# A change to a kernel

A Trainium2 kernel in raw Bass. Each change is traced through the code before it is run; then its result is given, and at the end why.

## The inputs

The reference program's inputs, by name, type and shape:

~~~text
x: float32 [32, 32, 128]
itok_B_0_63: int32 [32]
itok_B_0_2: int32 [32]
itok_B_0_7: int32 [32]
L0_cond_W: float32 [64, 128, 128]
L0_cond_b: float32 [64, 128]
L1_cond_W1: float32 [128, 32]
L1_cond_b1: float32 [32]
L1_cond_v: float32 [32]
L2_cond_weight: float32 [8, 128, 128]
L2_cond_bias: float32 [8, 128]
L3_cond_wi: float32 [512, 128]
L3_cond_wo: float32 [128, 512]
L3_cond_common_wi_a: float32 [16, 128]
L3_cond_common_wi_b: float32 [512, 16]
L3_cond_common_wo_a: float32 [16, 512]
L3_cond_common_wo_b: float32 [128, 16]
L3_cond_experts_wi_a: float32 [8, 16, 128]
L3_cond_experts_wi_b: float32 [8, 512, 16]
L3_cond_experts_wo_a: float32 [8, 16, 512]
L3_cond_experts_wo_b: float32 [8, 128, 16]
~~~

## The kernel

This version passes the check below. Parts that the changes do not touch are left out, as marked.

~~~python
from contextlib import ExitStack
import concourse.bass as bass
from concourse import mybir
F32 = mybir.dt.float32
F32R = mybir.dt.float32r
I32 = mybir.dt.int32
BF16 = mybir.dt.bfloat16
ALU = mybir.AluOpType
ACT = mybir.ActivationFunctionType
AX_X = mybir.AxisListType.X
P = 128
ALPHA = 2.0
NEG_INF = -1e30
CONSTS = (("ident", P), ("quad", P), ("dist", 32), ("own", 32), ("krow", 1), ("prow", 1))
def build_program(nc, x, ids, consts, W0, bias, w1, W2_t, wi_side, wo_side, common, out):
    B, S, D = x.shape
    NCAT = W0.shape[0]
    A = w1.shape[1] - 2
    E = W2_t.shape[1]
    R = common.shape[0]
    F = common.shape[1] // 2 - D
    Q = P // S
    NT = B // Q
    NG = NT // 2
    GB = 2 * Q
    HT = NT // 2
    HB = B // 2
    HN = HT * P
    NC = F // P
    assert D == P and S == 32 and A == 32 and E * R == P and HN == 512 and NT == 8 and NC == 4
    KB = NCAT + E
    CAT, TYPE, EXPERT = (slice(n * B, n * B + B) for n in range(3))
    PG = 3
    SG = GB - PG
    with ExitStack() as ctx:
        def sb(name, shape, dt=F32):
            return ctx.enter_context(nc.sbuf_tensor(name, shape, dt))
        def sem(name):
            return ctx.enter_context(nc.semaphore(name))
        bank = [ctx.enter_context(nc.psum_tensor(f"bank{i}", [P, 512], F32)) for i in range(8)]
        MIX0 = [bank[2], bank[3], bank[7], bank[5]]
        MIX = [bank[2], bank[3], bank[3], bank[2]]
        MIX2 = [bank[2], bank[3], bank[3], bank[2]]
        TURN1 = [bank[0], bank[1], bank[0], bank[1]]
        TURN = [bank[0], bank[1], bank[0], bank[1]]
        LOW2, OUT = bank[3], bank[4]
        RING = [bank[6], bank[7], bank[5]]
        consts_sb = sb("consts_sb", [P, sum(n for _, n in CONSTS)])
        cols, at = {}, 0
        for name, n in CONSTS:
            cols[name] = consts_sb[:, at:at + n]
            at += n
        ident = cols["ident"]
        quad = cols["quad"].rearrange("p (q s) -> p q s", q=Q)
        dist, own = cols["dist"], cols["own"]
        krow, prow = cols["krow"], cols["prow"]
        ids_sb = sb("ids_sb", [P, 3 * B], I32)
        ids_f = sb("ids_f", [P, 3 * B])
        oh_idf = sb("oh_idf", [KB, B])
        onehot = sb("onehot", [KB, NT, Q, S])
# ... lines 61 to 71 left out
        ex_mask = sb("ex_mask", [P, B])
        warm = sb("warm", [1, 1])
        busy = sb("busy", [P, 512], BF16)
        bias_rows = sb("bias_rows", [KB, 2 * D])
        w0_sb = sb("w0_sb", [P, B, D])
        w1_sb = sb("w1_sb", [P, A + 2])
        v_blocks = sb("v_blocks", [P, Q, S])
        w2_t = sb("w2_t", [P, E, D])
        w2_sel = sb("w2_sel", [P, B, D])
# ... lines 81 to 94 left out
        x1_t = sb("x1_t", [P, NT, P])
# ... lines 96 to 105 left out
        x2_t = sb("x2_t", [P, NT, P])
# ... lines 107 to 116 left out
        x_in = [sem(f"x_in{h}") for h in range(2)]
        w0_in = [sem(f"w0_in{g}") for g in range(NG)]
        w0_in_pool = [sem(f"w0_in_pool{g}") for g in range(NG)]
        ids_in, consts_in, w1_in, w2_in, bias_in, wi_in, wo_in, common_in = (sem(n) for n in (
            "ids_in", "consts_in", "w1_in", "w2_in", "bias_in", "wi_in", "wo_in", "common_in"))
        out_done = sem("out_done")
        w2_sel_pool = sem("w2_sel_pool")
        x0_turned, x1_turned, x2_turned, x3_turned = (sem(f"x{k}_turned") for k in range(4))
# ... lines 125 to 129 left out
        x0_t_ready, x1_t_ready, x2_t_ready, x3_hi_ready = (sem(n) for n in (
            "x0_t_ready", "x1_t_ready", "x2_t_ready", "x3_hi_ready"))
        warm_done, w2_sel_act, x0_t_ready_act, attn_ready, exp_ready = (sem(n) for n in (
            "warm_done", "w2_sel_act", "x0_t_ready_act", "attn_ready", "exp_ready"))
        hi_ready = {w: sem(w + "_hi_ready") for w in wide}
        low_hi_ready, hid_hi_ready, low2_hi_ready, mlp_copied = (sem(n) for n in (
            "low_hi_ready", "hid_hi_ready", "low2_hi_ready", "mlp_copied"))
# ... lines 137 to 139 left out
        mask_ready, cnt_step, cnt_ready, v_ready, wi_summed, wo_summed = (sem(n) for n in (
            "mask_ready", "cnt_step", "cnt_ready", "v_ready", "wi_summed", "wo_summed"))
# ... lines 142 to 144 left out
        probs_ready, den_ready, rden_ready, x2_ready, x3_ready, x3_lo_ready = (sem(n) for n in (
            "probs_ready", "den_ready", "rden_ready", "x2_ready", "x3_ready", "x3_lo_ready"))
        hid_used = sem("hid_used")
        low_m, low_lo_ready, hid_lo_ready, low2_m, low2_lo_ready, out_ready = (sem(n) for n in (
            "low_m", "low_lo_ready", "hid_lo_ready", "low2_m", "low2_lo_ready", "out_ready"))
        def tiles(g):
            return slice(2 * g, 2 * g + 2)
        def group_bank(b, w=P):
            return b[:, 0:2 * w].rearrange("p (t n) -> p t n", t=2)
        x_tok = x.rearrange("b s d -> (b s) d").rearrange("(t p) d -> p t d", p=P)
        out_tok = out.rearrange("b s d -> (b s) d").rearrange("(t p) d -> p t d", p=P)
        def gather_w0(eng, regs, b_first, landed):
            for k, reg in enumerate(regs):
                cat = eng.snap(reg, min_val=0, max_val=NCAT - 1)
                eng.dma_start(w0_sb[:, b_first + k, :], W0[bass.ds(cat, 1), :, :].rearrange("o d h -> (o d) h"))\
                   .then_inc(landed, 16)
        block = ctx.enter_context(nc.Block())
        @block.sync
        def _(sp):
            regs = [[sp.alloc_register(f"sp_cat{g}_{k}") for k in range(SG)] for g in range(2)]
            sp.load(regs[0], ids[0:1, 0:SG])
            gather_w0(sp, regs[0], 0, w0_in[0])
            sp.dma_start(w1_sb[:, :], w1).then_inc(w1_in, 16)
            for g in range(1, NG):
                sp.wait_ge(ids_in, 16)
                sp.load(regs[g % 2], ids_sb[0:1, GB * g:GB * g + SG])
                gather_w0(sp, regs[g % 2], GB * g, w0_in[g])
                if g == 1:
                    sp.dma_start(common_sb[:, :], common).then_inc(common_in, 16)
                    sp.dma_start(w2_t[:, :, :], W2_t).then_inc(w2_in, 16)
                    sp.dma_start(x0[:, HT:NT, :], x_tok[:, HT:NT, :]).then_inc(x_in[1], 16)
                    sp.dma_start(wi_side_sb[:, :], wi_side).then_inc(wi_in, 16)
            sp.dma_start(wo_side_sb[:, :], wo_side).then_inc(wo_in, 16)
            for h in range(2):
                for k in range(2):
                    g = 2 * h + k
                    sp.wait_ge(out_ready, g + 1)
                    sp.dma_start(out_tok[:, tiles(g), :], out_sb[:, tiles(g), :]).then_inc(out_done, 16)
            sp.wait_ge(out_done, 16 * NG)
        @block.gpsimd
        def _(pool):
            regs = [[pool.alloc_register(f"pool_cat{g}_{k}") for k in range(PG)] for g in range(2)]
            pool.load(regs[0], ids[0:1, SG:GB])
            gather_w0(pool, regs[0], SG, w0_in_pool[0])
            pool.wait_ge(ids_in, 16)
            for g in range(1, NG):
                pool.load(regs[g % 2], ids_sb[0:1, GB * g + SG:GB * g + GB])
                gather_w0(pool, regs[g % 2], GB * g + SG, w0_in_pool[g])
            ex_regs = [[pool.alloc_register(f"pool_ex{g}_{k}") for k in range(GB)] for g in range(2)]
            def select_w2(g):
                pool.load(ex_regs[g % 2], ids_sb[0:1, 2 * B + GB * g:2 * B + GB * g + GB])
                for k, reg in enumerate(ex_regs[g % 2], GB * g):
                    e = pool.snap(reg, min_val=0, max_val=E - 1)
                    pool.tensor_copy(w2_sel[:, k, :], w2_t[:, bass.ds(e, 1), :].rearrange("p o n -> p (o n)"))\
                        .then_inc(w2_sel_pool, 1)
            def weight_low(w):
                pool.wait_ge(hi_ready[w], 1)
                pool.tensor_tensor(split[w][1][:, :], wide[w], split[w][0][:, :].bitcast(F32), ALU.subtract)\
                    .then_inc(lo_ready[w], 1)
            pool.wait_ge(w2_in, 16)
            select_w2(1)
            weight_low("wi")
            weight_low("ewi_b")
            select_w2(2)
            weight_low("ewo_a")
            select_w2(3)
            weight_low("wo")
        @block.tensor
        def _(pe):
            def turn_x(src, g, b, done):
                for k in range(2):
                    mm = pe.transpose(b[:, k * P:k * P + P], src[:, 2 * g + k, 0:D], ident)
                mm.then_inc(done, 1)
            def keep_busy(n, b):
                for _ in range(n):
                    pe.matmul(b[:, :], busy[:, 0:P], busy[:, :], start=True, stop=True, skip_group_check=True)
            def turn_x0(h):
                pe.wait_ge(x_in[h], 16)
                for k in range(HT):
                    mm = pe.transpose(bank[5][:, k * P:k * P + P], x0[:, HT * h + k, :], ident)
                mm.then_inc(x0_turned, 1)
            def add_bias(g, b, k):
                for t in range(2):
                    pe.matmul(b[:, t * D:t * D + D], onehot[:, 2 * g + t, :, :].rearrange("k q s -> k (q s)"),
                              bias_rows[:, k * D:k * D + D], start=t == 0, stop=False, skip_group_check=True)
            def rows_times(src_t, w, b, g, done):
                for k in range(2):
                    for q in range(Q):
                        t = 2 * g + k
                        mm = pe.matmul(b[q * S:q * S + S, k * D:k * D + D], src_t[:, t, q * S:q * S + S],
                                       w[:, Q * t + q, :], start=False, stop=True, skip_group_check=True)
                mm.then_inc(done, 1)
            def layer0(g):
                pe.wait_ge(w0_in[g], 16 * SG)
                pe.wait_ge(w0_in_pool[g], 16 * PG)
                pe.wait_ge((x0_t_ready, x0_t_ready_act)[g // 2], 1)
                rows_times(x0_t, w0_sb, MIX0[g], g, l0_done)
            def turn_x1(g):
                pe.wait_ge(x1_ready, g + 1)
                turn_x(x1, g, TURN1[g], x1_turned)
            def attn_product(g):
                pe.wait_ge(x1_t_ready, g + 1)
                for q in range(Q):
                    mm = pe.matmul(MIX[g][q * S:q * S + S, 0:2 * S].rearrange("p (t l) -> p t l", t=2),
                                   w1_sb[:, 0:A], x1_t[:, tiles(g), q * S:q * S + S], start=True, stop=True)
                mm.then_inc(attn_in, 1)
            def score_product(g):
                pe.wait_ge(attn_ready, g + 1)
                pe.wait_ge(v_ready, 1)
                for q in range(Q):
                    mm = pe.matmul(MIX[g][q * S:q * S + S, 0:2 * S].rearrange("p (t l) -> p t l", t=2),
                                   v_blocks[:, q, :], attn[:, tiles(g), :], start=True, stop=True)
                mm.then_inc(scores_done, 1)
            def pool_rows(g):
                pe.wait_ge(probs_ready, g + 1)
                pe.wait_ge(ones_ready, 1)
                for k in range(2):
                    mm = pe.matmul(MIX[g][:, 256 * k:256 * k + D + 1],
                                   probs_b[:, 2 * g + k, :, :].rearrange("p q j -> p (q j)"),
                                   x1[:, 2 * g + k, 0:D + 1], start=True, stop=True)
                mm.then_inc(pooled, 1)
            def turn_x2(g):
                pe.wait_ge(x2_ready, 2 * (g + 1))
                turn_x(x2, g, TURN[g], x2_turned)
            def layer2(g):
                pe.wait_ge(x2_t_ready, g + 1)
                if g == 0:
                    pe.wait_ge(w2_sel_act, GB)
                else:
                    pe.wait_ge(w2_sel_pool, GB * g)
                rows_times(x2_t, w2_sel, MIX2[g], g, l2_done)
            def turn_x3(g):
                pe.wait_ge(x3_ready, g + 1)
                turn_x(x3, g, TURN[g], x3_turned)
            def three(acc, w, col, hi, lo, first, last):
                w_hi, w_lo = split[w]
                c = slice(col * P, col * P + P)
# ... lines 282 to 284 left out
            def ring(h, k):
                return RING[(5 * h + k) % 3][:, :]
            def half(a, h):
                return a[:, HN * h:HN * h + HN]
# ... lines 289 to 294 left out
            def low_rank(h):
                wait_ring(h, 0)
                pe.wait_ge(x3_hi_ready, 2 * (h + 1))
                pe.wait_ge(x3_lo_ready, 2 * (h + 1))
                three(ring(h, 0), "small", 0, half(x3_hi, h), half(x3_lo, h), True, True).then_inc(low_done, 1)
            def hidden_dense(h, c):
                wait_ring(h, c + 1)
                three(ring(h, c + 1), "wi", c, half(x3_hi, h), half(x3_lo, h), True, False)
            def hidden_low(h, c):
                if c == 0:
                    pe.wait_ge(low_hi_ready, h + 1)
                    pe.wait_ge(low_lo_ready, h + 1)
                three(ring(h, c + 1), "ewi_b", c, low_hi[0][h][:, :], low_lo[0][h][:, :], False, True)\
                    .then_inc(hid_done, 1)
            def out_low(h, c):
                pe.wait_ge(hid_hi_ready, 4 * h + c + 1)
                pe.wait_ge(hid_lo_ready, 4 * h + c + 1)
                if c == 0 and h == 1:
                    pe.wait_ge(low2_m, 1)
                mm = three(LOW2[:, :], "ewo_a", c, hid_hi[c][:, :], hid_lo[c][:, :], c == 0, c == NC - 1)
                if c == NC - 1:
                    mm.then_inc(low2_done, 1)
            def out_dense(h, c):
                if c == 0 and h == 1:
                    pe.wait_ge(mlp_copied, 2)
                mm = three(OUT[:, :], "wo", c, hid_hi[c][:, :], hid_lo[c][:, :], c == 0, False)
                mm.then_inc(hid_used, 1)
# ... lines 322 to 326 left out
            def turn_mlp(h):
                pe.wait_ge(x3_lo_ready, NG)
                for g in (2 * h, 2 * h + 1):
                    pe.wait_ge(mlp_copied, g + 1)
                    if h == 1:
                        pe.wait_ge(out_ready, g - 1)
                    for k in range(2):
                        t = 2 * (g % 2) + k
                        mm = pe.transpose(TURN[g][:, k * P:k * P + P], mlp_t[h][:, t * P:t * P + P], ident)
                    mm.then_inc(mlp_turned, 1)
# ... lines 337 to 340 left out
            def common_wo(c):
                mm = pe.matmul(bank[4][:, c * P:c * P + P], cwo_a[:, c * P:c * P + P], cwo_b, start=True, stop=True)
                if c == NC - 1:
                    mm.then_inc(wo_common, 1)
            pe.wait_ge(busy_ready, 1)
            keep_busy(8, bank[0])
            pe.wait_ge(consts_in, 16)
            turn_x0(0)
            pe.wait_ge(onehot_ready, 1)
            pe.wait_ge(bias_in, 16)
            add_bias(0, MIX0[0], 0)
            add_bias(1, MIX0[1], 0)
            keep_busy(3, bank[0])
            layer0(0)
            keep_busy(2, bank[1])
            turn_x1(0)
            keep_busy(1, bank[1])
            pe.wait_ge(w1_in, 16)
            attn_product(0)
            keep_busy(2, bank[1])
            layer0(1)
            score_product(0)
            keep_busy(1, bank[0])
# ... lines 364 to 373 left out
            pe.wait_ge(onehot_ready, 2)
            add_bias(2, MIX0[2], 0)
            turn_x0(1)
            for c in range(NC):
                common_wo(c)
            pool_rows(1)
            turn_x2(0)
            pe.wait_ge(x0_t_ready_act, 1)
            add_bias(3, MIX0[3], 0)
            pe.wait_ge(x2_ready, 2)
            add_bias(0, MIX2[0], 1)
            layer2(0)
            turn_x2(1)
            add_bias(1, MIX2[1], 1)
            turn_x3(0)
            layer2(1)
            layer0(2)
            turn_x3(1)
            layer0(3)
            pe.wait_ge(x3_lo_ready, 1)
            turn_x1(2)
            pe.wait_ge(hi_ready["small"], 1)
            pe.wait_ge(lo_ready["small"], 1)
            low_rank(0)
            pe.wait_ge(x3_ready, 2)
            attn_product(2)
            pe.wait_ge(hi_ready["wi"], 1)
            pe.wait_ge(lo_ready["wi"], 1)
            hidden_dense(0, 0)
            score_product(2)
            pe.wait_ge(x1_ready, 4)
            hidden_dense(0, 1)
            pe.wait_ge(x3_lo_ready, 2)
            turn_x1(3)
            hidden_dense(0, 2)
            attn_product(3)
            pe.wait_ge(hi_ready["ewi_b"], 1)
            pe.wait_ge(lo_ready["ewi_b"], 1)
            hidden_low(0, 0)
            pool_rows(2)
            hidden_low(0, 1)
            score_product(3)
            hidden_low(0, 2)
            turn_x2(2)
            hidden_dense(0, 3)
            add_bias(2, MIX2[2], 1)
            layer2(2)
            hidden_low(0, 3)
            turn_x3(2)
            pe.wait_ge(x3_ready, 3)
            pe.wait_ge(hi_ready["ewo_a"], 1)
            pe.wait_ge(lo_ready["ewo_a"], 1)
            out_low(0, 0)
            pool_rows(3)
            out_low(0, 1)
            out_low(0, 2)
            out_low(0, 3)
            turn_x2(3)
            add_bias(3, MIX2[3], 1)
            pe.wait_ge(hi_ready["wo"], 1)
            pe.wait_ge(lo_ready["wo"], 1)
            out_dense(0, 0)
            layer2(3)
            out_dense(0, 1)
            turn_x3(3)
            out_dense(0, 2)
            out_dense(0, 3)
            low_rank(1)
# ... lines 442 to 457 left out
            turn_mlp(1)
        @block.scalar
        def _(act):
            regs = [act.alloc_register(f"act_ex{k}") for k in range(GB)]
            def copy_turned(dst, b, g, col, turned, ready):
                act.wait_ge(turned, g + 1)
                act.copy(dst[:, tiles(g), :].rearrange("p t n -> p (t n)"), b[:, col:col + 2 * P]).then_inc(ready, 1)
            def select_w2(g):
                for k in range(GB):
                    e = act.snap(regs[GB * g + k], min_val=0, max_val=E - 1)
                    act.copy(w2_sel[:, GB * g + k, :], w2_t[:, bass.ds(e, 1), :].rearrange("p o n -> p (o n)"))\
                       .then_inc(w2_sel_act, 1)
            def copy_x0():
                act.wait_ge(x0_turned, 2)
                act.copy(x0_t[:, HT:NT, :].rearrange("p t n -> p (t n)"), bank[5][:, :]).then_inc(x0_t_ready_act, 1)
            def attn_tanh(g):
                act.wait_ge(attn_in, g + 1)
                act.activation(attn[:, tiles(g), :].rearrange("p t l -> p (t l)"), MIX[g][:, 0:2 * S], ACT.Tanh,
                               bias=w1_sb[:, A:A + 1]).then_inc(attn_ready, 1)
            def exp_scores(g):
                act.wait_ge(below_t_ready, g + 1)
                act.activation(probs_t[:, tiles(g), :].rearrange("p t l -> p (t l)"),
                               below_t[:, tiles(g), :].rearrange("p t l -> p (t l)"), ACT.Exp).then_inc(exp_ready, 1)
            def x3_high(g):
                act.wait_ge(x3_turned, g + 1)
                act.copy(x3_hi[:, 2 * P * g:2 * P * (g + 1)], TURN[g][:, 0:2 * P]).then_inc(x3_hi_ready, 1)
            def weight_high(w):
                act.copy(split[w][0][:, :], wide[w]).then_inc(hi_ready[w], 1)
            def low_high(k, h, m, ready, parts=1):
                for i in range(parts):
                    act.wait_ge(m, h + 1 + i)
                    c = slice(i * HN // parts, (i + 1) * HN // parts)
                    act.copy(low_hi[k][h][:, c], low[k][h][:, c]).then_inc(ready, 1)
            def hidden_high(h, c):
                act.wait_ge(hid_done, 4 * h + c + 1)
                if h == 1:
                    act.wait_ge(hid_used, c + 1)
                act.activation(hid_hi[c][:, :], RING[(5 * h + c + 1) % 3][:, :], ACT.Relu).then_inc(hid_hi_ready, 1)
            def copy_mlp(h):
                act.wait_ge(mlp_done, h + 1)
                for k in range(2):
                    c = slice(2 * P * k, 2 * P * (k + 1))
                    act.copy(mlp_t[h][:, c], OUT[:, c]).then_inc(mlp_copied, 1)
            act.dma_start(ids_sb[:, :], ids.partition_broadcast(P)).then_inc(ids_in, 16)
            act.dma_start(consts_sb[:, :], consts).then_inc(consts_in, 16)
            act.dma_start(x0[:, 0:HT, :], x_tok[:, 0:HT, :]).then_inc(x_in[0], 16)
            act.dma_start(bias_rows[:, :], bias).then_inc(bias_in, 16)
            act.wait_ge(ones_ready, 1)
            act.activation(warm[:, :], x1[0:1, 0, D:D + 1], ACT.Exp).then_inc(warm_done, 1)
            act.wait_ge(ids_in, 16)
            act.load(regs, ids_sb[0:1, 2 * B:2 * B + GB])
            copy_turned(x1_t, TURN1[0], 0, 0, x1_turned, x1_t_ready)
            attn_tanh(0)
            copy_turned(x1_t, TURN1[1], 1, 0, x1_turned, x1_t_ready)
            exp_scores(0)
            attn_tanh(1)
            act.wait_ge(w2_in, 16)
            select_w2(0)
            exp_scores(1)
            copy_x0()
            copy_turned(x2_t, TURN[0], 0, 0, x2_turned, x2_t_ready)
            act.wait_ge(wi_in, 16)
            weight_high("small")
            copy_turned(x2_t, TURN[1], 1, 0, x2_turned, x2_t_ready)
            act.wait_ge(wi_summed, 1)
            weight_high("wi")
            x3_high(0)
            weight_high("ewi_b")
            x3_high(1)
            copy_turned(x1_t, TURN1[2], 2, 0, x1_turned, x1_t_ready)
            act.wait_ge(wo_in, 16)
            weight_high("ewo_a")
            attn_tanh(2)
            low_high(0, 0, low_m, low_hi_ready)
            copy_turned(x1_t, TURN1[3], 3, 0, x1_turned, x1_t_ready)
            exp_scores(2)
            act.wait_ge(wo_summed, 1)
            weight_high("wo")
            attn_tanh(3)
            hidden_high(0, 0)
            hidden_high(0, 1)
            copy_turned(x2_t, TURN[2], 2, 0, x2_turned, x2_t_ready)
            exp_scores(3)
            hidden_high(0, 2)
            x3_high(2)
            hidden_high(0, 3)
            copy_turned(x2_t, TURN[3], 3, 0, x2_turned, x2_t_ready)
            x3_high(3)
            low_high(1, 0, low2_m, low2_hi_ready)
            low_high(0, 1, low_m, low_hi_ready)
# ... lines 548 to 553 left out
        def _(dve):
            def copy_x0():
                dve.wait_ge(x0_turned, 1)
                dve.tensor_copy(x0_t[:, 0:HT, :].rearrange("p t n -> p (t n)"), bank[5][:, :]).then_inc(x0_t_ready, 1)
            def make_x1(g):
                dve.wait_ge(l0_done, g + 1)
                dve.wait_ge(x_in[g // 2], 16)
                dve.tensor_tensor(x1[:, tiles(g), 0:D], group_bank(MIX0[g]), x0[:, tiles(g), :], ALU.add)\
                   .then_inc(x1_ready, 1)
            def below_top(g):
                t = tiles(g)
                dve.wait_ge(scores_done, g + 1)
                dve.scalar_tensor_tensor(out=scores[:, t, :], in0=hidden[:, t, :], scalar=NEG_INF,
                                         in1=group_bank(MIX[g], S), op0=ALU.mult, op1=ALU.add).then_inc(masked, 1)
                dve.wait_ge(masked, g + 1)
                dve.tensor_reduce(top[:, t], scores[:, t, :], AX_X, ALU.max).then_inc(top_ready, 1)
                dve.wait_ge(top_ready, g + 1)
                dve.tensor_tensor(below[:, t, :], scores[:, t, :], top[:, t].unsqueeze(2).to_broadcast([P, 2, S]),
                                  ALU.subtract).then_inc(below_ready, 1)
                dve.wait_ge(below_ready, g + 1)
                dve.transpose(below_t[:, t, :].rearrange("p t l -> p (t l)"),
                              below[:, t, :].rearrange("p t l -> p (t l)")).then_inc(below_t_ready, 1)
            def block_probs(g):
                dve.wait_ge(exp_ready, g + 1)
                for k in range(2):
                    ins = dve.tensor_tensor(probs_b[:, 2 * g + k, :, :],
                                            probs_t[:, 2 * g + k, :].unsqueeze(1).to_broadcast([P, Q, S]),
                                            quad[:, :, :], ALU.mult)
                ins.then_inc(probs_ready, 1)
            def make_den(g):
                t = tiles(g)
                dve.wait_ge(pooled, g + 1)
                dve.tensor_tensor(den[:, t], MIX[g][:, :].rearrange("p (t n) -> p t n", t=2)[:, :, D],
                                  cnt[:, t], ALU.mult).then_inc(den_ready, 1)
                dve.wait_ge(den_ready, g + 1)
                dve.reciprocal(rden[:, t], den[:, t]).then_inc(rden_ready, 1)
            def make_x2(g):
                dve.wait_ge(rden_ready, g + 1)
                for k in range(2):
                    dve.scalar_tensor_tensor(out=x2[:, 2 * g + k, :], in0=MIX[g][:, 256 * k:256 * k + D],
                                             scalar=rden[:, 2 * g + k:2 * g + k + 1], in1=x1[:, 2 * g + k, 0:D],
                                             op0=ALU.mult, op1=ALU.add).then_inc(x2_ready, 1)
            def make_x3(g):
                dve.wait_ge(l2_done, g + 1)
                dve.tensor_tensor(x3[:, tiles(g), :], group_bank(MIX2[g]), x2[:, tiles(g), :], ALU.add)\
                   .then_inc(x3_ready, 1)
            def x3_low(g):
                c = slice(2 * P * g, 2 * P * (g + 1))
                dve.wait_ge(x3_hi_ready, g + 1)
                dve.tensor_tensor(x3_lo[:, c], TURN[g][:, 0:2 * P], x3_hi[:, c].bitcast(F32), ALU.subtract)\
                   .then_inc(x3_lo_ready, 1)
            def add_common(w_sum, w_t, b, done, ready):
                dve.wait_ge(done, 1)
                dve.scalar_tensor_tensor(out=w_sum[:, :], in0=b[:, :], scalar=ALPHA, in1=w_t[:, 0:F],
                                         op0=ALU.mult, op1=ALU.add).then_inc(ready, 1)
# ... lines 609 to 612 left out
            def mask_low(k, h, b, done, m, parts=1):
                dve.wait_ge(done, h + 1)
                n = HB // parts
                for i in range(parts):
                    c = slice(i * n * S, (i + 1) * n * S)
                    dve.tensor_tensor(low[k][h][:, c].rearrange("p (b s) -> p b s", s=S),
                                      b[:, c].rearrange("p (b s) -> p b s", s=S),
                                      ex_mask[:, HB * h + i * n:HB * h + i * n + n].unsqueeze(2).to_broadcast([P, n, S]),
                                      ALU.mult).then_inc(m, 1)
            def low_low(k, h, hi_ready, ready, parts=1):
                for i in range(parts):
                    dve.wait_ge(hi_ready, h + 1 + i)
                    c = slice(i * HN // parts, (i + 1) * HN // parts)
                    dve.tensor_tensor(low_lo[k][h][:, c], low[k][h][:, c], low_hi[k][h][:, c].bitcast(F32),
                                      ALU.subtract).then_inc(ready, 1)
            def hidden_lo(h, c):
                dve.wait_ge(hid_hi_ready, 4 * h + c + 1)
                dve.scalar_tensor_tensor(out=hid_lo[c][:, :], in0=RING[(5 * h + c + 1) % 3][:, :], scalar=0.0,
                                         in1=hid_hi[c][:, :].bitcast(F32), op0=ALU.max, op1=ALU.subtract)\
                   .then_inc(hid_lo_ready, 1)
# ... lines 633 to 638 left out
            dve.memset(x1[:, :, D:D + 2], 1.0).then_inc(ones_ready, 1)
            dve.wait_ge(ids_in, 16)
            dve.tensor_copy(oh_idf[0:NCAT, :], ids_sb[0:NCAT, CAT]).then_inc(idf_ready, 1)
            dve.tensor_copy(oh_idf[NCAT:KB, :], ids_sb[NCAT:KB, EXPERT]).then_inc(idf_ready, 1)
            dve.tensor_copy(ids_f[:, :], ids_sb[:, :]).then_inc(idf_ready, 1)
            dve.wait_ge(consts_in, 16)
            dve.wait_ge(idf_ready, 2)
            for h in range(2):
                dve.tensor_scalar(onehot[:, HT * h:HT * h + HT, :, :].rearrange("p t q s -> p (t q) s"),
                                  oh_idf[:, HB * h:HB * h + HB].unsqueeze(2).to_broadcast([KB, HB, S]),
                                  krow[0:KB, :], None, ALU.is_equal).then_inc(onehot_ready, 1)
            dve.wait_ge(idf_ready, 3)
            dve.tensor_tensor(ty_own[:, :, :], ids_f[:, TYPE].rearrange("p (t q) -> p t q", q=Q),
                              quad[:, :, 0].unsqueeze(1).to_broadcast([P, NT, Q]), ALU.mult).then_inc(ty_step, 1)
            copy_x0()
            dve.wait_ge(ty_step, 1)
            dve.tensor_reduce(ty[:, :], ty_own[:, :, :], AX_X, ALU.add).then_inc(ty_step, 1)
            dve.wait_ge(ty_step, 2)
            for n, op in enumerate((ALU.is_equal, ALU.is_equal, ALU.is_ge)):
                dve.tensor_scalar(is_ty[:, n, :], ty[:, :], float(n), None, op).then_inc(ty_step, 1)
            dve.wait_ge(ty_step, 5)
            dve.tensor_tensor(hide_sign[:, :], is_ty[:, 0, :], is_ty[:, 1, :], ALU.subtract).then_inc(mask_step, 1)
            dve.wait_ge(mask_step, 1)
            dve.tensor_tensor(hide_side[:, :, :], hide_sign[:, :].unsqueeze(2).to_broadcast([P, NT, S]),
                              dist.unsqueeze(1).to_broadcast([P, NT, S]), ALU.mult).then_inc(mask_step, 1)
            dve.tensor_tensor(hide_own[:, :, :], is_ty[:, 2, :].unsqueeze(2).to_broadcast([P, NT, S]),
                              own.unsqueeze(1).to_broadcast([P, NT, S]), ALU.mult).then_inc(mask_step, 1)
            dve.wait_ge(mask_step, 3)
            dve.scalar_tensor_tensor(out=hidden[:, :, :], in0=hide_side[:, :, :], scalar=0.0, in1=hide_own[:, :, :],
                                     op0=ALU.is_gt, op1=ALU.add).then_inc(mask_ready, 1)
            make_x1(0)
            dve.wait_ge(w1_in, 16)
            dve.tensor_scalar(v_blocks[:, :, :], quad, w1_sb[:, A + 1:A + 2], None, ALU.mult).then_inc(v_ready, 1)
            dve.wait_ge(mask_ready, 1)
            dve.tensor_reduce(n_hidden[:, :], hidden[:, :, :], AX_X, ALU.add).then_inc(cnt_step, 1)
            dve.wait_ge(cnt_step, 1)
            dve.tensor_scalar(cnt[:, :], n_hidden[:, :], -1.0, float(S), ALU.mult, ALU.add).then_inc(cnt_ready, 1)
            make_x1(1)
            below_top(0)
# ... lines 678 to 698 left out
            dve.scalar_tensor_tensor(out=ex_mask[:, :], in0=ex_off[:, :], scalar=float(1 - R), in1=ex_le[:, :],
                                     op0=ALU.is_ge, op1=ALU.mult).then_inc(ex_ready, 1)
            dve.wait_ge(ex_ready, 1)
            mask_low(0, 0, RING[0], low_done, low_m)
            below_top(2)
            low_low(0, 0, low_hi_ready, low_lo_ready)
            block_probs(2)
            dve.wait_ge(wo_in, 16)
            add_common(wo_sum, wo_side_sb, bank[4], wo_common, wo_summed)
            make_den(2)
            make_x2(2)
            hidden_lo(0, 0)
            below_top(3)
            hidden_lo(0, 1)
            block_probs(3)
            make_x3(2)
            hidden_lo(0, 2)
            x3_low(2)
            hidden_lo(0, 3)
            make_den(3)
            make_x2(3)
            make_x3(3)
            mask_low(1, 0, LOW2, low2_done, low2_m)
            x3_low(3)
            low_low(1, 0, low2_hi_ready, low2_lo_ready)
# ... lines 724 to 732 left out
def kernel(x, itok_B_0_63, itok_B_0_2, itok_B_0_7, L0_cond_W, L0_cond_b, L1_cond_W1, L1_cond_b1, L1_cond_v,
# ... lines 734 to 740 left out
    S = x.shape[1]
    ncat, D = L0_cond_b.shape
    E = L2_cond_bias.shape[0]
    F = L3_cond_wi.shape[0]
    p = _np.arange(P)[:, None]
    l = _np.arange(S)[None, :]
    j = p % S
    parts = {"ident": _np.eye(P), "quad": p // S == _np.arange(P)[None, :] // S, "dist": l - j, "own": l == j,
             "krow": _np.where(p < ncat, p, p - ncat), "prow": p}
    consts = _np.concatenate([parts[name] for name, _ in CONSTS], axis=1).astype(_np.float32)
    bias = _np.zeros((ncat + E, 2 * D), L0_cond_b.dtype)
    bias[:ncat, :D] = L0_cond_b
    bias[ncat:, D:] = L2_cond_bias
    def by_chunk(w):
        return _np.asarray(w).reshape(F // P, P, -1).transpose(1, 0, 2).reshape(P, -1)
    def expert_t(w):
        return _np.asarray(w).transpose(0, 2, 1).reshape(P, -1)
    spread = lambda w: _np.tile(_np.asarray(w), P // S)[:, None]
    arrays = {
        "x": x,
        "ids": _np.concatenate([itok_B_0_63, itok_B_0_2, itok_B_0_7])[None, :],
        "consts": consts,
        "W0": L0_cond_W,
        "bias": bias,
        "w1": _np.concatenate([L1_cond_W1, spread(L1_cond_b1), spread(L1_cond_v)], axis=1),
        "W2_t": _np.asarray(L2_cond_weight).transpose(2, 0, 1),
        "wi_side": _np.concatenate([_np.asarray(L3_cond_wi).T, expert_t(L3_cond_experts_wi_b),
                                    _np.asarray(L3_cond_experts_wi_a).reshape(P, D).T,
# ... lines 769 to 776 left out
    dram = {name: nc.dram_tensor(name + "_dram", a.shape, _mybir.dt.from_np(a.dtype), kind="ExternalInput").ap()
            for name, a in arrays.items()}
    out = nc.dram_tensor("out_dram", tuple(x.shape), _mybir.dt.from_np(_np.dtype("float32")), kind="ExternalOutput").ap()
    build_program(nc, out=out, **dram)
# ... lines 781 to 783 left out
~~~

## The check

Each version is built for the chip and then run in the instruction-level simulator with its race detector on. The run must end, and the outputs must be finite and agree with the reference within bounds. A version can fail by a data race, a semaphore race, a deadlock, NaN or inf, wrong values, a read of memory that it has not written, or a refusal by the build. The simulator fills memory that was never written with NaN and refuses most reads of bytes that still belong to an earlier tile. The race detector takes semaphore waits and drains, with what follows from them, as order. Queue order serves between TensorE's matmuls and transposes, except in the row-tile case below; on another engine it does not order a compute instruction's write after an earlier compute instruction's read, whatever the distance. It also counts as data races, when nothing orders them, two engines on one PSUM bank and 32-partition quadrant, reads included; two matmuls from different row tiles of one tiling mode into one bank and quadrant; and two Pool instructions in which different Q7 cores both read or both write the same 16 partitions, the cores being counted from each operand's start partition. A wait on an engine's compute instruction covers its earlier compute instructions. Most reads of SBUF or PSUM bytes last written under another tensor's name are refused, padding included.

## Change 1, to the kernel above

~~~diff
--- before.py
+++ after.py
@@ -11,11 +11,12 @@
 P = 128
 ALPHA = 2.0
 NEG_INF = -1e30
-CONSTS = (("ident", P), ("quad", P), ("dist", 32), ("own", 32), ("krow", 1), ("prow", 1))
-def build_program(nc, x, ids, consts, W0, bias, w1, W2_t, wi_side, wo_side, common, out):
+FIRST = (("ident", P), ("quad", P), ("dist", 32), ("own", 32), ("krow", 1), ("prow", 1),
+         ("bias", 2 * P), ("w1", 32), ("b1", 1), ("v", 1))
+def build_program(nc, x, ids, first, W0, W2_t, wi_side, wo_side, common, out):
     B, S, D = x.shape
     NCAT = W0.shape[0]
-    A = w1.shape[1] - 2
+    A = dict(FIRST)["w1"]
     E = W2_t.shape[1]
     R = common.shape[0]
     F = common.shape[1] // 2 - D
@@ -32,6 +33,7 @@
     CAT, TYPE, EXPERT = (slice(n * B, n * B + B) for n in range(3))
     PG = 3
     SG = GB - PG
+    AW = GB + 2
     with ExitStack() as ctx:
         def sb(name, shape, dt=F32):
             return ctx.enter_context(nc.sbuf_tensor(name, shape, dt))
@@ -40,20 +42,21 @@
         bank = [ctx.enter_context(nc.psum_tensor(f"bank{i}", [P, 512], F32)) for i in range(8)]
         MIX0 = [bank[2], bank[3], bank[7], bank[5]]
         MIX = [bank[2], bank[3], bank[3], bank[2]]
-        MIX2 = [bank[2], bank[3], bank[3], bank[2]]
         TURN1 = [bank[0], bank[1], bank[0], bank[1]]
         TURN = [bank[0], bank[1], bank[0], bank[1]]
+        MIX2 = [b[:, 2 * P:] for b in TURN]
         LOW2, OUT = bank[3], bank[4]
         RING = [bank[6], bank[7], bank[5]]
-        consts_sb = sb("consts_sb", [P, sum(n for _, n in CONSTS)])
+        first_sb = sb("first_sb", [P, sum(n for _, n in FIRST)])
         cols, at = {}, 0
-        for name, n in CONSTS:
-            cols[name] = consts_sb[:, at:at + n]
+        for name, n in FIRST:
+            cols[name] = first_sb[:, at:at + n]
             at += n
         ident = cols["ident"]
         quad = cols["quad"].rearrange("p (q s) -> p q s", q=Q)
         dist, own = cols["dist"], cols["own"]
         krow, prow = cols["krow"], cols["prow"]
+        bias_rows = cols["bias"][0:KB, :]
         ids_sb = sb("ids_sb", [P, 3 * B], I32)
         ids_f = sb("ids_f", [P, 3 * B])
         oh_idf = sb("oh_idf", [KB, B])
@@ -72,9 +75,7 @@
         ex_mask = sb("ex_mask", [P, B])
         warm = sb("warm", [1, 1])
         busy = sb("busy", [P, 512], BF16)
-        bias_rows = sb("bias_rows", [KB, 2 * D])
         w0_sb = sb("w0_sb", [P, B, D])
-        w1_sb = sb("w1_sb", [P, A + 2])
         v_blocks = sb("v_blocks", [P, Q, S])
         w2_t = sb("w2_t", [P, E, D])
         w2_sel = sb("w2_sel", [P, B, D])
@@ -117,8 +118,8 @@
         x_in = [sem(f"x_in{h}") for h in range(2)]
         w0_in = [sem(f"w0_in{g}") for g in range(NG)]
         w0_in_pool = [sem(f"w0_in_pool{g}") for g in range(NG)]
-        ids_in, consts_in, w1_in, w2_in, bias_in, wi_in, wo_in, common_in = (sem(n) for n in (
-            "ids_in", "consts_in", "w1_in", "w2_in", "bias_in", "wi_in", "wo_in", "common_in"))
+        ids_in, first_in, w2_in, wi_in, wo_in, common_in = (sem(n) for n in (
+            "ids_in", "first_in", "w2_in", "wi_in", "wo_in", "common_in"))
         out_done = sem("out_done")
         w2_sel_pool = sem("w2_sel_pool")
         x0_turned, x1_turned, x2_turned, x3_turned = (sem(f"x{k}_turned") for k in range(4))
@@ -164,7 +165,6 @@
             regs = [[sp.alloc_register(f"sp_cat{g}_{k}") for k in range(SG)] for g in range(2)]
             sp.load(regs[0], ids[0:1, 0:SG])
             gather_w0(sp, regs[0], 0, w0_in[0])
-            sp.dma_start(w1_sb[:, :], w1).then_inc(w1_in, 16)
             for g in range(1, NG):
                 sp.wait_ge(ids_in, 16)
                 sp.load(regs[g % 2], ids_sb[0:1, GB * g:GB * g + SG])
@@ -190,10 +190,12 @@
             for g in range(1, NG):
                 pool.load(regs[g % 2], ids_sb[0:1, GB * g + SG:GB * g + GB])
                 gather_w0(pool, regs[g % 2], GB * g + SG, w0_in_pool[g])
-            ex_regs = [[pool.alloc_register(f"pool_ex{g}_{k}") for k in range(GB)] for g in range(2)]
+            ex_regs = [[pool.alloc_register(f"pool_ex{g}_{k}") for k in range(n)] for g, n in enumerate((GB, 2 * GB - AW))]
             def select_w2(g):
-                pool.load(ex_regs[g % 2], ids_sb[0:1, 2 * B + GB * g:2 * B + GB * g + GB])
-                for k, reg in enumerate(ex_regs[g % 2], GB * g):
+                regs = ex_regs[g == 1]
+                first = AW if g == 1 else GB * g
+                pool.load(regs, ids_sb[0:1, 2 * B + first:2 * B + GB * g + GB])
+                for k, reg in enumerate(regs, first):
                     e = pool.snap(reg, min_val=0, max_val=E - 1)
                     pool.tensor_copy(w2_sel[:, k, :], w2_t[:, bass.ds(e, 1), :].rearrange("p o n -> p (o n)"))\
                         .then_inc(w2_sel_pool, 1)
@@ -246,7 +248,7 @@
                 pe.wait_ge(x1_t_ready, g + 1)
                 for q in range(Q):
                     mm = pe.matmul(MIX[g][q * S:q * S + S, 0:2 * S].rearrange("p (t l) -> p t l", t=2),
-                                   w1_sb[:, 0:A], x1_t[:, tiles(g), q * S:q * S + S], start=True, stop=True)
+                                   cols["w1"], x1_t[:, tiles(g), q * S:q * S + S], start=True, stop=True)
                 mm.then_inc(attn_in, 1)
             def score_product(g):
                 pe.wait_ge(attn_ready, g + 1)
@@ -268,10 +270,9 @@
                 turn_x(x2, g, TURN[g], x2_turned)
             def layer2(g):
                 pe.wait_ge(x2_t_ready, g + 1)
-                if g == 0:
-                    pe.wait_ge(w2_sel_act, GB)
-                else:
-                    pe.wait_ge(w2_sel_pool, GB * g)
+                pe.wait_ge(w2_sel_act, AW if g else GB)
+                if g:
+                    pe.wait_ge(w2_sel_pool, GB * (g + 1) - AW)
                 rows_times(x2_t, w2_sel, MIX2[g], g, l2_done)
             def turn_x3(g):
                 pe.wait_ge(x3_ready, g + 1)
@@ -344,20 +345,16 @@
                     mm.then_inc(wo_common, 1)
             pe.wait_ge(busy_ready, 1)
             keep_busy(8, bank[0])
-            pe.wait_ge(consts_in, 16)
+            pe.wait_ge(first_in, 16)
             turn_x0(0)
             pe.wait_ge(onehot_ready, 1)
-            pe.wait_ge(bias_in, 16)
             add_bias(0, MIX0[0], 0)
+            layer0(0)
             add_bias(1, MIX0[1], 0)
-            keep_busy(3, bank[0])
-            layer0(0)
-            keep_busy(2, bank[1])
             turn_x1(0)
             keep_busy(1, bank[1])
-            pe.wait_ge(w1_in, 16)
             attn_product(0)
-            keep_busy(2, bank[1])
+            keep_busy(1, bank[1])
             layer0(1)
             score_product(0)
             keep_busy(1, bank[0])
@@ -374,35 +371,32 @@
             pe.wait_ge(onehot_ready, 2)
             add_bias(2, MIX0[2], 0)
             turn_x0(1)
-            for c in range(NC):
-                common_wo(c)
+            common_wo(0)
             pool_rows(1)
             turn_x2(0)
-            pe.wait_ge(x0_t_ready_act, 1)
-            add_bias(3, MIX0[3], 0)
-            pe.wait_ge(x2_ready, 2)
             add_bias(0, MIX2[0], 1)
             layer2(0)
             turn_x2(1)
             add_bias(1, MIX2[1], 1)
+            common_wo(1)
             turn_x3(0)
             layer2(1)
             layer0(2)
             turn_x3(1)
+            pe.wait_ge(x0_t_ready_act, 1)
+            add_bias(3, MIX0[3], 0)
             layer0(3)
-            pe.wait_ge(x3_lo_ready, 1)
-            turn_x1(2)
             pe.wait_ge(hi_ready["small"], 1)
             pe.wait_ge(lo_ready["small"], 1)
             low_rank(0)
-            pe.wait_ge(x3_ready, 2)
-            attn_product(2)
+            turn_x1(2)
             pe.wait_ge(hi_ready["wi"], 1)
             pe.wait_ge(lo_ready["wi"], 1)
             hidden_dense(0, 0)
-            score_product(2)
+            attn_product(2)
             pe.wait_ge(x1_ready, 4)
             hidden_dense(0, 1)
+            score_product(2)
             pe.wait_ge(x3_lo_ready, 2)
             turn_x1(3)
             hidden_dense(0, 2)
@@ -410,32 +404,33 @@
             pe.wait_ge(hi_ready["ewi_b"], 1)
             pe.wait_ge(lo_ready["ewi_b"], 1)
             hidden_low(0, 0)
+            score_product(3)
+            hidden_low(0, 1)
             pool_rows(2)
-            hidden_low(0, 1)
-            score_product(3)
             hidden_low(0, 2)
+            common_wo(2)
+            common_wo(3)
+            hidden_dense(0, 3)
             turn_x2(2)
-            hidden_dense(0, 3)
             add_bias(2, MIX2[2], 1)
+            hidden_low(0, 3)
             layer2(2)
-            hidden_low(0, 3)
-            turn_x3(2)
-            pe.wait_ge(x3_ready, 3)
             pe.wait_ge(hi_ready["ewo_a"], 1)
             pe.wait_ge(lo_ready["ewo_a"], 1)
             out_low(0, 0)
             pool_rows(3)
+            turn_x3(2)
             out_low(0, 1)
             out_low(0, 2)
-            out_low(0, 3)
             turn_x2(3)
             add_bias(3, MIX2[3], 1)
+            out_low(0, 3)
+            layer2(3)
             pe.wait_ge(hi_ready["wo"], 1)
             pe.wait_ge(lo_ready["wo"], 1)
             out_dense(0, 0)
-            layer2(3)
+            turn_x3(3)
             out_dense(0, 1)
-            turn_x3(3)
             out_dense(0, 2)
             out_dense(0, 3)
             low_rank(1)
@@ -458,14 +453,14 @@
             turn_mlp(1)
         @block.scalar
         def _(act):
-            regs = [act.alloc_register(f"act_ex{k}") for k in range(GB)]
-            def copy_turned(dst, b, g, col, turned, ready):
+            regs = [act.alloc_register(f"act_ex{k}") for k in range(AW)]
+            def copy_turned(dst, b, g, turned, ready):
                 act.wait_ge(turned, g + 1)
-                act.copy(dst[:, tiles(g), :].rearrange("p t n -> p (t n)"), b[:, col:col + 2 * P]).then_inc(ready, 1)
-            def select_w2(g):
-                for k in range(GB):
-                    e = act.snap(regs[GB * g + k], min_val=0, max_val=E - 1)
-                    act.copy(w2_sel[:, GB * g + k, :], w2_t[:, bass.ds(e, 1), :].rearrange("p o n -> p (o n)"))\
+                act.copy(dst[:, tiles(g), :].rearrange("p t n -> p (t n)"), b[:, 0:2 * P]).then_inc(ready, 1)
+            def select_w2(first, last):
+                for k in range(first, last):
+                    e = act.snap(regs[k], min_val=0, max_val=E - 1)
+                    act.copy(w2_sel[:, k, :], w2_t[:, bass.ds(e, 1), :].rearrange("p o n -> p (o n)"))\
                        .then_inc(w2_sel_act, 1)
             def copy_x0():
                 act.wait_ge(x0_turned, 2)
@@ -473,7 +468,7 @@
             def attn_tanh(g):
                 act.wait_ge(attn_in, g + 1)
                 act.activation(attn[:, tiles(g), :].rearrange("p t l -> p (t l)"), MIX[g][:, 0:2 * S], ACT.Tanh,
-                               bias=w1_sb[:, A:A + 1]).then_inc(attn_ready, 1)
+                               bias=cols["b1"]).then_inc(attn_ready, 1)
             def exp_scores(g):
                 act.wait_ge(below_t_ready, g + 1)
                 act.activation(probs_t[:, tiles(g), :].rearrange("p t l -> p (t l)"),
@@ -499,49 +494,49 @@
                     c = slice(2 * P * k, 2 * P * (k + 1))
                     act.copy(mlp_t[h][:, c], OUT[:, c]).then_inc(mlp_copied, 1)
             act.dma_start(ids_sb[:, :], ids.partition_broadcast(P)).then_inc(ids_in, 16)
-            act.dma_start(consts_sb[:, :], consts).then_inc(consts_in, 16)
+            act.dma_start(first_sb[:, :], first).then_inc(first_in, 16)
             act.dma_start(x0[:, 0:HT, :], x_tok[:, 0:HT, :]).then_inc(x_in[0], 16)
-            act.dma_start(bias_rows[:, :], bias).then_inc(bias_in, 16)
             act.wait_ge(ones_ready, 1)
             act.activation(warm[:, :], x1[0:1, 0, D:D + 1], ACT.Exp).then_inc(warm_done, 1)
             act.wait_ge(ids_in, 16)
-            act.load(regs, ids_sb[0:1, 2 * B:2 * B + GB])
-            copy_turned(x1_t, TURN1[0], 0, 0, x1_turned, x1_t_ready)
+            act.load(regs, ids_sb[0:1, 2 * B:2 * B + AW])
+            copy_turned(x1_t, TURN1[0], 0, x1_turned, x1_t_ready)
             attn_tanh(0)
-            copy_turned(x1_t, TURN1[1], 1, 0, x1_turned, x1_t_ready)
+            copy_turned(x1_t, TURN1[1], 1, x1_turned, x1_t_ready)
             exp_scores(0)
             attn_tanh(1)
             act.wait_ge(w2_in, 16)
-            select_w2(0)
+            select_w2(0, GB)
             exp_scores(1)
+            select_w2(GB, AW)
             copy_x0()
-            copy_turned(x2_t, TURN[0], 0, 0, x2_turned, x2_t_ready)
+            copy_turned(x2_t, TURN[0], 0, x2_turned, x2_t_ready)
             act.wait_ge(wi_in, 16)
             weight_high("small")
-            copy_turned(x2_t, TURN[1], 1, 0, x2_turned, x2_t_ready)
+            copy_turned(x2_t, TURN[1], 1, x2_turned, x2_t_ready)
             act.wait_ge(wi_summed, 1)
             weight_high("wi")
             x3_high(0)
             weight_high("ewi_b")
             x3_high(1)
-            copy_turned(x1_t, TURN1[2], 2, 0, x1_turned, x1_t_ready)
+            copy_turned(x1_t, TURN1[2], 2, x1_turned, x1_t_ready)
+            low_high(0, 0, low_m, low_hi_ready)
+            attn_tanh(2)
             act.wait_ge(wo_in, 16)
             weight_high("ewo_a")
-            attn_tanh(2)
-            low_high(0, 0, low_m, low_hi_ready)
-            copy_turned(x1_t, TURN1[3], 3, 0, x1_turned, x1_t_ready)
+            copy_turned(x1_t, TURN1[3], 3, x1_turned, x1_t_ready)
             exp_scores(2)
-            act.wait_ge(wo_summed, 1)
-            weight_high("wo")
             attn_tanh(3)
             hidden_high(0, 0)
             hidden_high(0, 1)
-            copy_turned(x2_t, TURN[2], 2, 0, x2_turned, x2_t_ready)
+            copy_turned(x2_t, TURN[2], 2, x2_turned, x2_t_ready)
             exp_scores(3)
             hidden_high(0, 2)
+            act.wait_ge(wo_summed, 1)
+            weight_high("wo")
+            hidden_high(0, 3)
             x3_high(2)
-            hidden_high(0, 3)
-            copy_turned(x2_t, TURN[3], 3, 0, x2_turned, x2_t_ready)
+            copy_turned(x2_t, TURN[3], 3, x2_turned, x2_t_ready)
             x3_high(3)
             low_high(1, 0, low2_m, low2_hi_ready)
             low_high(0, 1, low_m, low_hi_ready)
@@ -641,12 +636,13 @@
             dve.tensor_copy(oh_idf[0:NCAT, :], ids_sb[0:NCAT, CAT]).then_inc(idf_ready, 1)
             dve.tensor_copy(oh_idf[NCAT:KB, :], ids_sb[NCAT:KB, EXPERT]).then_inc(idf_ready, 1)
             dve.tensor_copy(ids_f[:, :], ids_sb[:, :]).then_inc(idf_ready, 1)
-            dve.wait_ge(consts_in, 16)
+            dve.wait_ge(first_in, 16)
             dve.wait_ge(idf_ready, 2)
             for h in range(2):
                 dve.tensor_scalar(onehot[:, HT * h:HT * h + HT, :, :].rearrange("p t q s -> p (t q) s"),
                                   oh_idf[:, HB * h:HB * h + HB].unsqueeze(2).to_broadcast([KB, HB, S]),
                                   krow[0:KB, :], None, ALU.is_equal).then_inc(onehot_ready, 1)
+            dve.tensor_scalar(v_blocks[:, :, :], quad, cols["v"], None, ALU.mult).then_inc(v_ready, 1)
             dve.wait_ge(idf_ready, 3)
             dve.tensor_tensor(ty_own[:, :, :], ids_f[:, TYPE].rearrange("p (t q) -> p t q", q=Q),
                               quad[:, :, 0].unsqueeze(1).to_broadcast([P, NT, Q]), ALU.mult).then_inc(ty_step, 1)
@@ -658,6 +654,7 @@
                 dve.tensor_scalar(is_ty[:, n, :], ty[:, :], float(n), None, op).then_inc(ty_step, 1)
             dve.wait_ge(ty_step, 5)
             dve.tensor_tensor(hide_sign[:, :], is_ty[:, 0, :], is_ty[:, 1, :], ALU.subtract).then_inc(mask_step, 1)
+            make_x1(0)
             dve.wait_ge(mask_step, 1)
             dve.tensor_tensor(hide_side[:, :, :], hide_sign[:, :].unsqueeze(2).to_broadcast([P, NT, S]),
                               dist.unsqueeze(1).to_broadcast([P, NT, S]), ALU.mult).then_inc(mask_step, 1)
@@ -666,9 +663,6 @@
             dve.wait_ge(mask_step, 3)
             dve.scalar_tensor_tensor(out=hidden[:, :, :], in0=hide_side[:, :, :], scalar=0.0, in1=hide_own[:, :, :],
                                      op0=ALU.is_gt, op1=ALU.add).then_inc(mask_ready, 1)
-            make_x1(0)
-            dve.wait_ge(w1_in, 16)
-            dve.tensor_scalar(v_blocks[:, :, :], quad, w1_sb[:, A + 1:A + 2], None, ALU.mult).then_inc(v_ready, 1)
             dve.wait_ge(mask_ready, 1)
             dve.tensor_reduce(n_hidden[:, :], hidden[:, :, :], AX_X, ALU.add).then_inc(cnt_step, 1)
             dve.wait_ge(cnt_step, 1)
@@ -700,23 +694,23 @@
                                      op0=ALU.is_ge, op1=ALU.mult).then_inc(ex_ready, 1)
             dve.wait_ge(ex_ready, 1)
             mask_low(0, 0, RING[0], low_done, low_m)
+            low_low(0, 0, low_hi_ready, low_lo_ready)
             below_top(2)
-            low_low(0, 0, low_hi_ready, low_lo_ready)
             block_probs(2)
+            hidden_lo(0, 0)
+            below_top(3)
+            make_den(2)
+            make_x2(2)
+            block_probs(3)
+            hidden_lo(0, 1)
             dve.wait_ge(wo_in, 16)
             add_common(wo_sum, wo_side_sb, bank[4], wo_common, wo_summed)
-            make_den(2)
-            make_x2(2)
-            hidden_lo(0, 0)
-            below_top(3)
-            hidden_lo(0, 1)
-            block_probs(3)
+            hidden_lo(0, 2)
             make_x3(2)
-            hidden_lo(0, 2)
-            x3_low(2)
-            hidden_lo(0, 3)
             make_den(3)
             make_x2(3)
+            hidden_lo(0, 3)
+            x3_low(2)
             make_x3(3)
             mask_low(1, 0, LOW2, low2_done, low2_m)
             x3_low(3)
@@ -745,24 +739,22 @@
     p = _np.arange(P)[:, None]
     l = _np.arange(S)[None, :]
     j = p % S
+    repeat = lambda w: _np.tile(_np.asarray(w), P // S)[:, None]
+    bias = _np.zeros((P, 2 * D), L0_cond_b.dtype)
+    bias[:ncat, :D] = L0_cond_b
+    bias[ncat:ncat + E, D:] = L2_cond_bias
     parts = {"ident": _np.eye(P), "quad": p // S == _np.arange(P)[None, :] // S, "dist": l - j, "own": l == j,
-             "krow": _np.where(p < ncat, p, p - ncat), "prow": p}
-    consts = _np.concatenate([parts[name] for name, _ in CONSTS], axis=1).astype(_np.float32)
-    bias = _np.zeros((ncat + E, 2 * D), L0_cond_b.dtype)
-    bias[:ncat, :D] = L0_cond_b
-    bias[ncat:, D:] = L2_cond_bias
+             "krow": _np.where(p < ncat, p, p - ncat), "prow": p,
+             "bias": bias, "w1": L1_cond_W1, "b1": repeat(L1_cond_b1), "v": repeat(L1_cond_v)}
     def by_chunk(w):
         return _np.asarray(w).reshape(F // P, P, -1).transpose(1, 0, 2).reshape(P, -1)
     def expert_t(w):
         return _np.asarray(w).transpose(0, 2, 1).reshape(P, -1)
-    spread = lambda w: _np.tile(_np.asarray(w), P // S)[:, None]
     arrays = {
         "x": x,
         "ids": _np.concatenate([itok_B_0_63, itok_B_0_2, itok_B_0_7])[None, :],
-        "consts": consts,
+        "first": _np.concatenate([_np.asarray(parts[name], _np.float32) for name, _ in FIRST], axis=1),
         "W0": L0_cond_W,
-        "bias": bias,
-        "w1": _np.concatenate([L1_cond_W1, spread(L1_cond_b1), spread(L1_cond_v)], axis=1),
         "W2_t": _np.asarray(L2_cond_weight).transpose(2, 0, 1),
         "wi_side": _np.concatenate([_np.asarray(L3_cond_wi).T, expert_t(L3_cond_experts_wi_b),
                                     _np.asarray(L3_cond_experts_wi_a).reshape(P, D).T,
~~~

### Trace

1. The hunks, in order.
- `CONSTS` becomes `FIRST` and gains `bias`, `w1`, `b1`, `v`; the signature takes `first`; `A` comes from `FIRST`.
- `AW = GB + 2` is added.
- `MIX2` moves from banks 2, 3, 3, 2 to `b[:, 2 * P:]` of `TURN`, banks 0, 1, 0, 1; `first_sb` replaces `consts_sb`; `bias_rows` is a view of it.
- The tensors `bias_rows` and `w1_sb` go; `first_in` replaces `consts_in`, `w1_in`, `bias_in`.
- SP loses the `w1` DMA.
- Pool `select_w2` and `ex_regs` are resized; `w2_sel`, `w2_sel_pool`.
- `attn_product` reads `cols["w1"]`; `layer2` gets new waits on `w2_sel_act` and `w2_sel_pool`.
- PE order changes throughout; waits on `x3_lo_ready` 1, `x2_ready` 2, `x3_ready` 2 and 3 go; `common_wo` is spread out (bank 4).
- ACT: `AW` registers, `select_w2(first, last)`, `cols["b1"]`, one DMA fewer, reordered body.
- DVE: `first_in`, `v_blocks` and `make_x1(0)` earlier, reordered tail.
- Host: `bias` padded to P rows, all packed in `first`.

2. Numbers. S = 32, Q = 4, NT = 8, B = 32, NG = 4, GB = 8, AW = 10. `first_sb` has 128+128+32+32+1+1+256+32+1+1 = 612 fp32 columns, all 128 rows supplied by the host. It replaces 322 + 256 + 34 = 612 columns, so SBUF does not grow.

3. Is `first_sb` landed before each new read? PE has `pe.wait_ge(first_in, 16)` before `add_bias` and `attn_product`. DVE has `dve.wait_ge(first_in, 16)` before the `v_blocks` instruction. ACT reads `cols["b1"]` after `act.wait_ge(attn_in, g + 1)`, an increment from PE behind its `first_in` wait. The name `first` inside both `select_w2` functions is local, so `act.dma_start(first_sb[:, :], first)` still sees the DRAM tensor. All operands are fp32 SBUF views starting at partition 0.

4. Are the `w2_sel` counts right? ACT writes rows 0..7, then 8..9: `w2_sel_act` reaches 8, then 10. Pool, g = 1: `ex_regs[True]` has 16 − 10 = 6 registers, loaded from ids 10..15, rows 10..15, count 6. g = 2: `ex_regs[False]`, 8 registers, rows 16..23, count 14. g = 3: rows 24..31, count 22. `layer2` waits for `GB * (g + 1) - AW` = 6, 14, 22, and for `w2_sel_act` 8 at g = 0, 10 afterwards. Each count equals the rows that group needs, and each semaphore has one incrementing engine.

5. The opening PE order. `add_bias(0)` and `layer0(0)` use bank 2, `add_bias(1)` bank 3, `turn_x1(0)` bank 0, `keep_busy(1, bank[1])` bank 1. `attn_product(0)` overwrites bank 2 after `turn_x1(0)` waited `x1_ready` 1, the increment of `make_x1(0)`, which is the reader of bank 2. `make_x1(0)` carries its own waits `l0_done` and `x_in[0]`, so moving it up is covered. PE lines 364 to 373 and DVE lines 678 to 698 are left out, as are parts of `common_wi`, `three`, `wait_ring`, `weight_low`; nothing here rests on them.

6. `MIX2[0]` in bank 0: who else is on that bank at `add_bias(0, MIX2[0], 1)`? The PE sequence is now `turn_x2(0)`, `add_bias(0, MIX2[0], 1)`, `layer2(0)`.
- `turn_x2(0)` transposes into `TURN[0]`, bank 0 columns 0..255, and its last transpose does `mm.then_inc(done, 1)`: `x2_turned` = 1.
- ACT `copy_turned(x2_t, TURN[0], 0, x2_turned, x2_t_ready)` waits `x2_turned` ≥ 1 and reads `b[:, 0:2 * P]`, bank 0, all 128 partitions.
- `add_bias` writes `b[:, t * D:t * D + D]` of the view: bank 0 columns 256..383 and 384..511, all 128 partitions. The function has no wait, and none is printed between it and `turn_x2(0)`.

7. Does anything order those two? The ACT wait covers the transposes and earlier PE work; the two bias matmuls come after the increment. In the other direction PE first learns of the copy at `pe.wait_ge(x2_t_ready, g + 1)` inside `layer2(0)`, which stands after `add_bias`. That copy depends on `turn_x2(0)`, so no PE wait before `turn_x2(0)` can cover it. The columns are disjoint, but the check counts two engines on one bank and quadrant, and the Trainium skill, "PSUM — Partial Sum Buffer", states that a different address in the same bank and quadrant still collides. Before the change this `add_bias` wrote bank 2, away from the copy. A PE write and an ACT read on bank 0 are unordered on every schedule: a data race.

8. The same pattern at the other groups. g = 1: `turn_x2(1)` then `add_bias(1, MIX2[1], 1)` on bank 1, against `copy_turned(x2_t, TURN[1], 1, ...)`. g = 2: `turn_x2(2)`, `add_bias(2, MIX2[2], 1)` on bank 0. g = 3: the same on bank 1. The wait on `x2_t_ready` follows the bias matmuls each time, so the fault repeats four times.

9. The rest of `MIX2`. `rows_times` follows the `x2_t_ready` wait. `make_x3(g)` waits `l2_done`; `turn_x3(g)` waits `x3_ready` g + 1 before writing the same bank. Between `add_bias(1)` and `layer2(1)` come `common_wo(1)` on bank 4 and `turn_x3(0)` on bank 0, so the written-bits of bank 1 stay as the bias left them.

10. The removed waits. `x2_ready` 2 is already inside `turn_x2(0)`. `turn_x1(2)` on bank 0 now follows `low_rank(0)`, which waits `x3_lo_ready` 2 and `x3_hi_ready` 2. `attn_product(2)` writes bank 3, whose last printed reader is now `make_x2(1)`, covered by `x2_ready` 4 in `turn_x2(1)`. `out_low(0, 0)` writes bank 3 after `turn_x2(2)` waited `x2_ready` 6. `add_bias(3, MIX0[3], 0)` keeps `x0_t_ready_act` in front of it for bank 5.

11. Is there a cycle in the new orders? `score_product(3)` needs `attn_tanh(3)`, behind `exp_scores(2)`, which needs `below_top(2)` and `score_product(2)`, earlier on PE. `turn_x2(2)` needs `make_x2(2)`, behind `hidden_lo(0, 0)` and `below_top(3)`, fed by `hidden_low(0, 0)` and `score_product(3)`, both earlier. `block_probs(3)` needs `exp_scores(3)`, behind the copy of `turn_x2(2)`, which does not need `block_probs(3)`. `add_common` needs `common_wo(3)`, issued before `turn_x2(2)`; `weight_high("wo")` follows it and precedes `hidden_high(0, 3)`, and PE waits for `hi_ready["wo"]` only after `layer2(3)`. The printed lines form no cycle here.

12. Weighing. The packing, the register counts and the `w2_sel` counts hold, and no refusal or deadlock shows in the printed lines. The one fault is certain on every schedule: `add_bias(0, MIX2[0], 1)` writes bank 0 while the ACT copy of `TURN[0]` may read it, with the ordering wait placed one call too late; groups 1 to 3 repeat it. The forecast is a data race, a PSUM bank conflict on bank 0, reported at group 0 of layer 2.

Verdict before the run: it fails with a data race (chance of passing: 4 in 100).

### Result

The version failed with a data race.

~~~text
PsumBankConflict: PSUM bank conflict (core 0): Activation READ(bank0) and the earlier PE WRITE(bank0) both use PSUM bank 0, partitions 0-31, and nothing orders them: the earlier instruction is PE instruction #76 and engine Activation is only synchronized with PE instructions through #74.
Prior Instruction I-623 :  PE Matmult out=[dt.float32@bank0_set+384:[[512, 128], [1, 128]]] in=[dt.float32@first_sb_set+450:[[612, 72], [1, 128]], dt.float32@onehot_set+128:[[1024, 72], [1, 128]]] start_tensor_calc=False stop_tensor_calc=False tile_size=(128, 128) tile_position=(0, 0) 
Current Instruction I-1046 : ACT TensorCopy wait:S[x2_turned]>=1 out=[dt.float32@x2_t_set:[[1024, 128], [1, 256]]] in=[dt.float32@bank0_set:[[512, 128], [1, 256]]]  update:S[x2_t_ready]++1
~~~

## Trying a fix

Steps 6 to 8 found this. PE #76 is the t = 1 bias matmul at bank 0 column 384; ACT's `x2_turned` wait reaches only #74. All four `add_bias` calls directly follow `turn_x2`, so moving the `x2_t_ready` wait there orders every copy first.

~~~diff
--- before.py
+++ after.py
@@ -269,6 +269,6 @@
                 pe.wait_ge(x2_ready, 2 * (g + 1))
                 turn_x(x2, g, TURN[g], x2_turned)
+                pe.wait_ge(x2_t_ready, g + 1)
             def layer2(g):
-                pe.wait_ge(x2_t_ready, g + 1)
                 pe.wait_ge(w2_sel_act, AW if g else GB)
                 if g:
~~~

PE now learns of each copy before its bias matmuls touch that bank, and `layer2` keeps the wait through queue order. The earlier wait could deadlock, but ACT reaches each copy using only PE work issued before it: `hidden_low(0, 1)` for group 2, `hidden_low(0, 3)` and `turn_x3(2)` for group 3. Counts and space stay unchanged. The remaining risk is a second fault in the reordered tail or left-out lines; passing is likely. Chance of passing: 86 in 100.

The patched version passed the check.

The run confirms that ordering the copy before the bias matmuls ends the reported conflict and builds no deadlock; the patched version was not run on a chip. For groups 0 and 1 the argument against a deadlock rested on left-out lines: both copies stand behind `exp_scores(1)`, which needs `below_top(1)`, and that call is not printed. It does not show that groups 1 to 3 would have failed, since the patch covers all four at once. It cures the fault: `MIX2` stays in banks 0 and 1. Given up is the overlap of the bias matmuls with ACT's copy of x2.

## Why change 1 failed

The deciding rule: two engines on one bank and quadrant must be ordered, even on disjoint columns. The check applies it, and the Trainium skill, "PSUM — Partial Sum Buffer", gives it for trn2: where such accesses overlap, an error is raised and readers mostly get wrong data. A chip is exposed too (not run). In the original kernel the same calls did not meet these copies, because `MIX2` was in banks 2 and 3 and `TURN` in banks 0 and 1.

The trace in hindsight. The forecast was right, by the right cause; steps 6 and 7 decided it. A wording of step 10 is false: it calls `make_x2(1)` the last printed reader of bank 3, but that call is not printed. The repeats of step 8 at groups 1 to 3 were not reported; the patched version orders all four. Its pass settles that the build accepts the packing and that the check finds no deadlock or further race in the new orders. Steps 10 and 11 rested partly on left-out lines: the places of `make_x2(1)` and `x3_low(1)` and the body of `wait_ring` are not printed. The pass agrees with their conclusions without testing each removed wait alone.

To carry over. When an accumulator is moved into free columns of a PSUM bank already in use, list every other engine's access to that bank and quadrant, and check that a wait orders each against the new matmuls. A wait inside the following call does not cover matmuls issued before it.
